# A change to a kernel

A Trainium2 kernel in raw Bass. Each change is traced through the code before it is run; then its result is given, and at the end why.

## The inputs

From the reference program:

~~~python
kernel_name = 'mk_vit_tower_d2_tok_img256_r4_f50cce'
~~~

The reference program's inputs, by name, type and shape:

~~~text
x: float32 [16, 3, 128, 128]
L0_tok_conv_w: float32 [64, 3, 16, 16]
L0_tok_conv_b: float32 [64]
L0_tok_ln_w: float32 [64]
L0_tok_ln_b: float32 [64]
L0_tok_qkv_w: float32 [192, 64]
L0_tok_qkv_b: float32 [192]
L0_tok_proj_w: float32 [64, 64]
L0_tok_proj_b: float32 [64]
L0_tok_ff_w1: float32 [256, 64]
L0_tok_ff_b1: float32 [256]
L0_tok_ff_w2: float32 [64, 256]
L0_tok_ff_b2: float32 [64]
L0_attn_ln_gamma: float32 [64]
L0_attn_ln_beta: float32 [64]
L0_attn_Wq: float32 [64, 64]
L0_attn_bq: float32 [64]
L0_attn_Wk: float32 [64, 64]
L0_attn_bk: float32 [64]
L0_attn_Wv: float32 [64, 64]
L0_attn_bv: float32 [64]
L0_attn_Wpos: float32 [64, 64]
L0_attn_u_bias: float32 [4, 16]
L0_attn_v_bias: float32 [4, 16]
L0_attn_Wout: float32 [64, 64]
L0_attn_bout: float32 [64]
L0_ffn_gate_w: float32 [64, 16]
L0_ffn_gate_b: float32 [16]
L0_ffn_w1: float32 [16, 64, 128]
L0_ffn_b1: float32 [16, 128]
L0_ffn_w2: float32 [16, 128, 64]
L0_ffn_b2: float32 [16, 64]
L0_ffn_gamma: float32 [64]
L0_ffn_beta: float32 [64]
L1_attn_w_qkv: float32 [192, 64]
L1_attn_w_proj: float32 [64, 64]
L1_attn_qn_w: float32 [2]
L1_attn_kn_w: float32 [2]
L1_ffn_ln1_w: float32 [64]
L1_ffn_ln2_w: float32 [64]
L1_ffn_wq: float32 [64, 64]
L1_ffn_wk: float32 [32, 64]
L1_ffn_wv: float32 [32, 64]
L1_ffn_wo: float32 [64, 64]
L1_ffn_router_w: float32 [8, 64]
L1_ffn_w1: float32 [8, 170, 64]
L1_ffn_w2: float32 [8, 64, 170]
L1_ffn_w3: float32 [8, 170, 64]
~~~

## The kernel

This version passes the check below. Parts that the changes do not touch are left out, as marked.

~~~python
from contextlib import ExitStack
import numpy as np
import concourse.bass as bass
from concourse import mybir
F32 = mybir.dt.float32
BF16 = mybir.dt.bfloat16
F32R = mybir.dt.float32r
U16 = mybir.dt.uint16
U32 = mybir.dt.uint32
ALU = mybir.AluOpType
ACT = mybir.ActivationFunctionType
AX = mybir.AxisListType
B, C, IMG, PATCH = 16, 3, 128, 16
D = 64
S = (IMG // PATCH) ** 2
NB = B // 2
NT = NB * S
NQ = NT // 128
KC = C * PATCH * PATCH // 128
FF = 256
E0, F0 = 16, 128
E1, F1 = 8, 170
H1ROWS = E1 * F1
# ... lines 24 to 31 stand in the diff
    "third": [("gate", 2 * E0), ("gate_b", E0), ("iota", E0), ("b2", 128), ("b1", E0), ("gamma", D), ("beta", D),
              ("wqk2", 256), ("wv2", 2 * D), ("wp2", 128), ("maskr", 8), ("maskg", 4), ("cols2", 4),
              ("wq3", 128), ("wqs3", 128), ("wk3", 128), ("wks3", 128), ("wv3", 2 * D), ("wo3", 128),
              ("rope_c", S), ("rope_s", S), ("router", 2 * E1)],
    "half": [("identb", 128), ("causal", 512), ("eye3", 2 * E0), ("sel1", 2 * H1ROWS)],
}
COL0 = ["conv_b", "ln_w", "ln_b", "ff_b1a", "ff_b1b", "ff_b2"]
COL1 = ["bq0", "bk0", "bv0", "bp0", "gamma1", "beta1", "bq1", "bk1", "bv1", "u1", "v1"]
# ... lines 40 to 46 stand in the diff
        sems = {}
        def sem(name):
            if name not in sems:
                sems[name] = ctx.enter_context(nc.semaphore(name))
            return sems[name]
        P = [ctx.enter_context(nc.psum_tensor(f"bank{i}", [128, 512], F32)) for i in range(8)]
        pos_scratch = nc.dram_tensor("pos_scratch", [2, NB // 2, 8, (S + 1) * S], F32, kind="Internal").ap()
        xt = sb("xt", [128, KC, 2 * NT])
        pk = {n: sb(f"pack_{n}", [128, width(n)], U16 if n == "half" else F32) for n in PACKS}
        w = {}
        for n, items in PACKS.items():
            at = 0
            for name, cols in items:
                w[name] = pk[n][:, at:at + cols].bitcast(BF16) if n == "half" else pk[n][:, at:at + cols]
                at += cols
        col = {}
        for base, names in (("cols0", COL0), ("cols1", COL1), ("cols2", COL2)):
            for i, name in enumerate(names):
                col[name] = w[base][:, i:i + 1]
        ident = w["ident"]
# ... lines 67 to 75 left out
            return sb(name, [128, NT])
        conv_t, xn0, h0_t, a0_t, h1_t, h2_t = (big(n) for n in ("conv_t", "xn0", "h0_t", "a0_t", "h1_t", "h2_t"))
        centred, xn = big("centred"), big("xn")
        hid = [sb(f"hid{i}", [128, NT]) for i in range(4)]
        pe_b = sb("pe_b", [128, S])
        stats = sb("stats", [128, 8, 6])
        mv = sb("mv", [128, 8, 2])
# ... lines 83 to 89 stand in the diff
        R = [sb(f"R{i}", [128, 512]) for i in range(2)]
        L = [qv_bd[:, 4 * i:4 * i + 4, :] for i in range(2)]
        cen_s = [sb(f"cen_s{i}", [128, 512]) for i in range(2)]
        prob = [sb(f"prob{i}", [128, 512]) for i in range(2)]
        prob_t = [sb(f"prob_t{i}", [128, 512]) for i in range(2)]
        rowmax = [sb(f"rowmax{i}", [128, 8]) for i in range(2)]
        rowsum = [sb(f"rowsum{i}", [128, 32]) for i in range(2)]
# ... lines 97 to 104 left out
        p_pos = sb("p_pos", [128, 4, S])
        pos_all = sb("pos_all", [128, 4, 8, S + 1])
        shifted_all = sb("shifted_all", [128, 4, 8, S])
        pos_sb = [pos_all[:, i] for i in range(4)]
        shifted = [shifted_all[:, i] for i in range(4)]
        xa_t, h2_n, h2_nb, h3_n, y_n, y_t, z_t = (big(n) for n in ("xa_t", "h2_n", "h2_nb", "h3_n", "y_n", "y_t", "z_t"))
# ... lines 111 to 159 left out
        attn1 = Attn(4, 1.0 / 8.0, V4, w["mask4"],
                     dict(q=4, k_psum=2, k=1, v_psum=1, v=2, keys=4, context=4, context_t=4, context_sb=1), shift=True)
        attn2 = Attn(8, 1.0 / np.sqrt(2.0), V32, w["maskr"],
                     dict(q=2, k=1, v_psum=1, v=4, context=NB, context_t=NB, context_sb=1), units=4 * NB)
        attn3 = Attn(4, 1.0 / 4.0, V4, w["mask4"],
                     dict(q=2, k=1, v_psum=1, v=2, keys=4, context=4, context_t=4, context_sb=1), causal=True)
        N32 = 4 * NB
# ... lines 167 to 173 stand in the diff
                     "egap", "gates", "gates3", "gates_turned", "gates3_turned", "gates_sb",
                     "up0", "gate_b0", "relu0", "hid0", "moe0_out", "z", "z_turned", "h4",
                     "xb_n", "xb_turned", "xb", "qk_psum", "sq", "ms", "root", "qk_n", "qk_turned",
                     "ops2", "ot", "ots", "on", "h5_psum", "h5", "xc_n", "xc_turned", "xc", "x_n",
                     "rope_psum", "rope_q", "x2_psum", "x2", "fin", "f_n", "f_turned", "f",
                     "gate1_psum", "shift1", "exp1", "gates1", "gates31", "gates1_turned", "gates1_sb",
                     "a1", "b1", "g1", "silu1", "hid1", "moe1_out", "o_sb", "o_turned", "out_ready"):
            sem(name)
        for n in range(2):
            for what in ("up", "gelu", "down"):
                sem(f"ffn{n}_{what}")
        s_x = [sem(f"patches{k}") for k in range(KC)]
        s_pos_out = [sem(f"pos_out{i}") for i in range(4)]
        s_pos_in = [sem(f"pos_in{i}") for i in range(4)]
        block = ctx.enter_context(nc.Block())
        @block.sync
        def _(sp):
# ... lines 191 to 196 stand in the diff
            sp.dma_start(w2_sb[:], moe0_w2).then_inc(sems["moe0_down"], 16)
            sp.dma_start(d1_sb[:], moe1_w2).then_inc(sems["moe1_down"], 16)
            sp.wait_ge(sems["conv"], 1)
            for h in range(2):
                sp.dma_start(raw0[64 * h:64 * h + 64, :], moe0_w1).then_inc(sems["moe0"], 16)
            for h in range(2):
                sp.dma_start(raw1[64 * h:64 * h + 64, 0:H1ROWS], moe1_w1).then_inc(sems["moe1"], 16)
                sp.dma_start(raw1[64 * h:64 * h + 64, H1ROWS:2 * H1ROWS], moe1_w3).then_inc(sems["moe1"], 16)
            for u in range(4):
                sp.wait_ge(sems["pos_sb"], u + 1)
                for h in range(2):
                    sp.dma_start(pos_scratch[h, u].rearrange("g (i t) -> i g t", t=S + 1),
                                 pos_sb[u][64 * h:64 * h + 64]).then_inc(s_pos_out[u], 16)
            for u in range(4):
                sp.wait_ge(s_pos_out[u], 32)
                for h in range(2):
                    sp.dma_start(shifted[u][64 * h:64 * h + 64],
                                 pos_scratch[h, u][:, S:].rearrange("g (i t) -> i g t", t=S)
                                 ).then_inc(s_pos_in[u], 16)
            sp.wait_ge(sems["out_ready"], 1)
            sp.dma_start(out, out_n[:]).then_inc(sems["out"], 16)
            sp.wait_ge(sems["out"], 16)
        @block.tensor
        def _(pe):
            mm = nc.tensor.matmul
            def turn(dst, src):
                for q in range(NQ):
                    last = nc.tensor.transpose(dst[:, 128 * q:128 * q + 128], src[:, 128 * q:128 * q + 128], ident)
                return last
            def ffn(n, src):
                banks = [P[i] for i in (2, 3, 4, 5)]
                for f in range(2):
                    for h in range(2):
                        lhs = w["up_lo" if h == 0 else "up_hi"][:, 128 * f:128 * f + 128]
                        mm(banks[2 * f + h][:], lhs, src[:], start=True, stop=True).then_inc(sems[f"ffn{n}_up"], 1)
                for f in range(2):
                    for h in range(2):
                        pe.wait_ge(sems[f"ffn{n}_gelu"], 2 * f + h + 1)
                        last = mm(P[7][64 * h:64 * h + 64, :], w["down"][:, D * f:D * f + D], hid[2 * f + h][:],
                                  start=(f == 0), stop=(f == 1))
                last.then_inc(sems[f"ffn{n}_down"], 1)
            def values(a, src, wv):
                for b in range(NB):
                    for o in range(2):
                        last = mm(P[7][64 * o:64 * o + 64, D * b:D * b + D], src[:, S * b:S * b + S],
                                  wv[:, D * o:D * o + D], start=True, stop=True)
                last.then_inc(a.s("v_psum"), 1)
            def context_t(a, u, images):
                a.wait(pe, "context", u + 1)
                for n, b in enumerate(images):
                    for h in range(2):
                        last = mm(P[6][64 * h:64 * h + 64, S * b:S * b + S], ctx_n[u % 2][:, D * n:D * n + D],
                                  ident[:, 64 * h:64 * h + 64], start=True, stop=True)
                last.then_inc(a.s("context_t"), 1)
            def turn_probs(a, u):
# ... lines 252 to 254 left out
                for x in range(4):
                    last = nc.tensor.transpose(P[2 + u % 2][:, 128 * x:128 * x + 128],
                                               prob[u % 2][:, 128 * x:128 * x + 128], ident)
                last.then_inc(a.s("turned"), 1)
            def attention(a):
                wide = 2 * (a.hd + 1)
                for step in range(a.units + 4):
                    u = step
                    if u < a.units:
# ... lines 264 to 268 left out
                        cols = 512 // a.per
                        for n in range(a.per):
                            if a.causal:
                                mm(P[u % 2][:, cols * n:cols * n + cols], identb, w["causal"][:, 0:cols],
                                   start=True, stop=False)
                            last = mm(P[u % 2][:, cols * n:cols * n + cols], q_bd[:, a.per * u + n, :],
                                      R[u % 2][:, cols * n:cols * n + cols], start=not a.causal, stop=True)
# ... lines 276 to 301 left out
            pe.wait_ge(sems["second"], 16)
            mm(P[6][:, 0:S], w["wpos"][0:64, :], w["pe_s"][0:64, :], start=True, stop=True).then_inc(sems["setup_pos"], 1)
            pe.wait_ge(sems["first"], 16)
            for k in range(KC):
                pe.wait_ge(s_x[k], 16)
                for h in range(2):
                    last = mm(P[0][64 * h:64 * h + 64, :], w["conv_w"][:, D * k:D * k + D],
                              xt[:, k, NT * h:NT * h + NT], start=(k == 0), stop=(k == KC - 1))
            last.then_inc(sems["conv"], 1)
            pe.wait_ge(sems["conv_t"], 1)
            turn(P[1], conv_t).then_inc(sems["conv_n"], 1)
# ... lines 313 to 318 stand in the diff
            mm(P[4][:], w["wq0"], a0_t[:], start=True, stop=True).then_inc(attn0.s("k_psum"), 1)
            mm(P[5][:], w["wk0"], a0_t[:], start=True, stop=True).then_inc(attn0.s("k_psum"), 1)
            values(attn0, a0_t, w["wv0"])
            attention(attn0)
            attn0.wait(pe, "context_sb", 2)
            mm(P[0][:], w["wp0"], ctx_t[:], start=True, stop=True).then_inc(sems["h1_psum"], 1)
            pe.wait_ge(sems["h1"], 1)
            ffn(1, h1_t)
# ... lines 327 to 360 left out
            for q in range(NQ):
                last = nc.tensor.transpose(P[6][0:32, 128 * q:128 * q + 128],
                                           gates[:, 2 * q:2 * q + 2, :].rearrange("p a b -> p (a b)"), ident)
# ... lines 364 to 405 left out
            for o in range(2):
                for q in range(NQ):
                    last = nc.tensor.transpose(P[4 + o][:, 128 * q:128 * q + 128], qk_n[:, q, o, :], ident)
                last.then_inc(sems["qk_turned"], 1)
            a = attn2
            for step in range(N32 + 7):
# ... lines 412 to 437 left out
                if 0 <= u < N32 and u % 4 == 3:
# ... lines 439 to 442 left out
                    for g in range(4):
                        last = nc.tensor.transpose(P[7][:, 128 * g:128 * g + 128],
                                                   out_ts[b % 2][:, 128 * g:128 * g + 128], ident)
# ... lines 446 to 499 left out
            pe.wait_ge(sems["o_sb"], 1)
            turn(P[0], o_t).then_inc(sems["o_turned"], 1)
        @block.scalar
        def _(act):
            ac = nc.scalar.activation
            def gelu(n):
                for i in range(4):
# ... lines 507 to 512 stand in the diff
                   ACT.Copy).then_inc(a.s("v"), 1)
            def attention(a, units):
                for step in range(units + 1):
                    u = step
                    if u < units:
                        a.wait(act, "centred", u + 1)
                        if u >= 2:
                            a.wait(act, "turned", u - 1)
                        ac(prob[u % 2][:], cen_s[u % 2][:], ACT.Exp, scale=a.scale).then_inc(a.s("probs"), 1)
                    u = step - 1
                    if 0 <= u < units:
# ... lines 524 to 526 left out
                        ac(prob_t[u % 2][:], P[2 + u % 2][:], ACT.Copy).then_inc(a.s("probs_t"), 1)
                        if units == N32 and u % 4 == 1 and u > 4:
                            gather(u // 4 - 1)
                if units == N32:
                    gather(NB - 1)
            def gather(b):
                attn2.wait(act, "mixed", 4 * b + 4)
# ... lines 534 to 543 stand in the diff
            ac(k_t[:], P[5][:], ACT.Identity, bias=col["bk0"]).then_inc(attn0.s("k"), 1)
            ac(q_bd[0:64, :, 0:64], heads(P[4][0:64, :], NB), ACT.Identity,
# ... lines 546 to 556 stand in the diff
            attn1.wait(act, "k_psum", 1)
            ac(qv_bd[0:64, :, 0:64], heads(P[4][0:64, :], NB), ACT.Identity,
               bias=bqv[0:64]).then_inc(attn1.s("q"), 1)
            ac(q_bd[0:64, :, 0:64], heads(P[4][0:64, :], NB), ACT.Identity,
               bias=bqu[0:64]).then_inc(attn1.s("q"), 1)
            attn1.wait(act, "k_psum", 2)
            ac(k_t[:], P[5][:], ACT.Identity, bias=col["bk1"]).then_inc(attn1.s("k"), 1)
            even_values(attn1)
            for u in range(4):
# ... lines 566 to 574 stand in the diff
            ac(egap[:], gap[:], ACT.Exp).then_inc(sems["egap"], 1)
            act.wait_ge(sems["gates_turned"], 1)
            ac(gates_t[:], P[6][0:32, :], ACT.Copy).then_inc(sems["gates_sb"], 1)
            UB = [P[0], P[1], P[5], P[6]]
            for i in range(2 * E0):
                act.wait_ge(sems["up0"], i + 1)
                if i >= 2:
# ... lines 582 to 587 stand in the diff
            for n in range(2):
                act.wait_ge(sems["qk_psum"], n + 1)
                ac(sq[:, 512 * n:512 * n + 512], P[2 + n][:], ACT.Square).then_inc(sems["sq"], 1)
            attn2.wait(act, "v_psum", 1)
            v_in = P[7][:].rearrange("p (b h g d) -> p b h g d", b=NB, h=2, d=2)
            v_out = V32.rearrange("p (b g) c -> p b g c", b=NB)
            for h in range(2):
# ... lines 595 to 618 stand in the diff
                if i >= 2:
                    act.wait_ge(sems["hid1"], i - 1)
                ac(relu_h[i % 2][0:rows, :], P[i % 2][0:rows, :], ACT.Silu).then_inc(sems["silu1"], 1)
            act.wait_ge(sems["moe1_out"], 1)
            ac(o_t[:], P[4][:], ACT.Copy).then_inc(sems["o_sb"], 1)
        @block.vector
        def _(dve):
            v = nc.vector
            steps = [0]
            def link(ins):
                steps[0] += 1
                ins.then_inc(sems["dve_step"], 1)
                dve.wait_ge(sems["dve_step"], steps[0])
            def link_all(ins):
                steps[0] += 1
                ins.then_inc(sems["dve_step"], 1)
            def moments(src):
                for g in range(8):
                    link_all(v.bn_stats(stats[:, g, :], src[:, D * g:D * g + D]))
                dve.wait_ge(sems["dve_step"], steps[0])
# ... lines 639 to 648 stand in the diff
                return v.tensor_tensor(heads(dst, 8), heads(centred[:], 8), over(r, D), ALU.mult)
            EPS = 1e-5
            def double_norm(src, dst, done, eps2):
                moments(src)
# ... lines 653 to 659 stand in the diff
                v.tensor_copy(a.V[64:128, :, a.hd + 1:2 * a.hd + 1],
                              P[7][64:128, :].rearrange("p (a b) -> p a b", b=a.hd)).then_inc(a.s("v"), 1)
            def centre_scores(a, u):
                a.wait(dve, "scores", u + 1)
                if u >= 2:
                    a.wait(dve, "probs", u - 1)
                src = P[u % 2][:]
                if a.shift:
                    dve.wait_ge(s_pos_in[u], 32)
                    src = cen_s[u % 2][:]
                    link(v.tensor_tensor(src, P[u % 2][:], shifted[u].rearrange("p g t -> p (g t)"), ALU.add))
                link(v.tensor_reduce(rowmax[u % 2][:], heads(src, 8), AX.X, ALU.max))
                v.tensor_tensor(heads(cen_s[u % 2][:], 8), heads(src, 8), over(rowmax[u % 2][:], S),
                                ALU.subtract).then_inc(a.s("centred"), 1)
            def normalise(a, u):
# ... lines 675 to 678 left out
                link(v.reciprocal(rowsum[u % 2][:, 0:8], o[:, :, a.hd]))
# ... lines 680 to 687 left out
            def one_hots(n, done):
# ... lines 689 to 691 left out
                dve.wait_ge(sems["dve_step"], steps[0])
                for k in range(2):
                    link_all(v.tensor_tensor(hot[k][:, :, 0:n], hot[k][:, :, 0:n], over(w12[:, :, k], n), ALU.mult))
                dve.wait_ge(sems["dve_step"], steps[0])
# ... lines 696 to 698 left out
            def split3(n, done):
# ... lines 700 to 703 left out
                link(v.tensor_copy(part(0), g))
                link(v.tensor_tensor(r, g, part(0), ALU.subtract))
                link(v.tensor_copy(part(1), r))
                v.tensor_tensor(part(2), r, part(1), ALU.subtract).then_inc(sems[done], 1)
            def split_x(src, ready, done):
# ... lines 709 to 712 left out
                dve.wait_ge(sems["dve_step"], steps[0])
                for h in range(2):
                    p, other = slice(64 * h, 64 * h + 64), slice(64 - 64 * h, 128 - 64 * h)
                    v.tensor_tensor(x_split[h][other, :], src[p, :], x_split[h][p, :].bitcast(F32),
                                    ALU.subtract).then_inc(sems[done], 1)
            dve.wait_ge(sems["second"], 16)
            dve.wait_ge(sems["setup_pos"], 1)
            v.tensor_tensor(p_pos[:], each(P[6][:, 0:S], 4), over(w["mask4"], S), ALU.mult).then_inc(sems["p_pos"], 1)
            dve.wait_ge(sems["conv_n"], 1)
# ... lines 722 to 728 stand in the diff
            v.scalar_tensor_tensor(out=heads(h0_t[:], NB), in0=heads(P[2][:], NB), scalar=col["ln_w"],
                                   in1=each(pe_b[:], NB), op0=ALU.mult, op1=ALU.add).then_inc(sems["h0"], 1)
            dve.wait_ge(sems["ffn0_down"], 1)
            v.tensor_scalar(a0_t[:], P[7][:], col["ff_b2"], None, ALU.add).then_inc(attn0.s("context_sb"), 1)
            dve.wait_ge(sems["zeros"], 5)
            attn0.wait(dve, "k_psum", 1)
            v.tensor_scalar(q_bd[64:128, :, 64:128], heads(P[4][64:128, :], NB), col["bq0"][64:128], None,
# ... lines 736 to 752 left out
                            ALU.add).then_inc(attn1.s("q"), 1)
            odd_values(attn1)
            attention(attn1)
            dve.wait_ge(sems["h3_psum"], 1)
            dve.wait_ge(sems["h2_nb"], 1)
            v.tensor_tensor(h3_n[:], P[0][:], h2_nb[:], ALU.add).then_inc(sems["h3"], 1)
            dve.wait_ge(sems["h3"], 1)
# ... lines 760 to 766 stand in the diff
            dve.wait_ge(sems["gate_psum"], 1)
            link(v.tensor_tensor(logit[:], P[7][:, 0:8 * E0].rearrange("p (g e) -> p g e", g=8),
                                 each(w["gate_b"], 8), ALU.add))
            for g in range(8):
                link_all(v.max(top8[:, g, :], logit[:, g, :]))
            dve.wait_ge(sems["dve_step"], steps[0])
            for g in range(8):
                link_all(v.max_index(top8i[:, g, :], top8[:, g, :], logit[:, g, :]))
            v.tensor_tensor(gap[:], top8[:, :, 1], top8[:, :, 0], ALU.subtract).then_inc(sems["gap"], 1)
            dve.wait_ge(sems["dve_step"], steps[0])
            link(v.tensor_copy(topf[:], top8i[:]))
            dve.wait_ge(sems["egap"], 1)
            link(v.tensor_scalar(wsum[:], egap[:], 1.0, None, ALU.add))
            link(v.reciprocal(w12[:, :, 0], wsum[:]))
            link(v.tensor_tensor(w12[:, :, 1], w12[:, :, 0], egap[:], ALU.mult))
            one_hots(E0, "gates")
            dve.wait_ge(sems["zeros"], 5)
            split3(E0, "gates3")
            dve.wait_ge(sems["gates3_turned"], 1)
            v.tensor_copy(gates_t3[:], P[5][:].bitcast(BF16)[:, 0:NT]).then_inc(sems["gates_sb"], 1)
            for i in range(2 * E0):
                dve.wait_ge(sems["relu0"], i + 1)
                dve.wait_ge(sems["gate_b0"], i + 1)
                v.tensor_tensor(gated[i % 4][:], P[2 + i % 2][:], relu_h[i % 2][:], ALU.mult).then_inc(sems["hid0"], 1)
            dve.wait_ge(sems["moe0_out"], 1)
            v.tensor_tensor(z_t[:], P[4][:], y_t[:], ALU.add).then_inc(sems["z"], 1)
            dve.wait_ge(sems["z_turned"], 1)
# ... lines 794 to 800 stand in the diff
            v.tensor_tensor(h4_n[:], centred[:], h3_nb[:], ALU.add).then_inc(sems["h4"], 1)
            dve.wait_ge(sems["h4"], 1)
# ... lines 803 to 809 stand in the diff
                pair = sq[:, 512 * n:512 * n + 512].rearrange("p (a d) -> p a d", d=2)
                link(v.tensor_tensor(qk_ms[:, 256 * n:256 * n + 256], pair[:, :, 0], pair[:, :, 1], ALU.add))
                v.tensor_scalar(qk_ms[:, 256 * n:256 * n + 256], qk_ms[:, 256 * n:256 * n + 256], 0.5, 1e-6,
                                ALU.mult, ALU.add).then_inc(sems["ms"], 1)
            attn2.wait(dve, "v_psum", 1)
            v_in = P[7][:].rearrange("p (b h g d) -> p b h g d", b=NB, h=2, d=2)
            v_out = V32.rearrange("p (b g) c -> p b g c", b=NB)
            for h in range(2):
                v.tensor_copy(v_out[64:128, :, :, 6 * h + 3:6 * h + 5], v_in[64:128, :, h]).then_inc(attn2.s("v"), 1)
            dve.wait_ge(sems["root"], 1)
            link(v.reciprocal(qk_ms, qk_r))
# ... lines 821 to 827 left out
            def normalise32(b):
# ... lines 829 to 834 left out
                for h in range(2):
                    p = slice(64 * h, 64 * h + 64)
                    of = o[p, :, 6 * h:6 * h + 6].rearrange("p a (o d) -> p a o d", o=2)
                    link_all(v.reciprocal(rs[p], of[:, :, :, 2]))
                dve.wait_ge(sems["dve_step"], steps[0])
# ... lines 840 to 851 left out
                if 0 <= u < N32 and u % 4 == 3:
                    normalise32(u // 4)
            dve.wait_ge(sems["h5_psum"], 1)
            v.tensor_tensor(h5_n[:], P[0][:], h4_n[:], ALU.add).then_inc(sems["h5"], 1)
            dve.wait_ge(sems["h5"], 1)
            moments(h5_n)
            link(v.tensor_scalar(rin[:, 8:16], mv[:, :, 1], EPS, None, ALU.add))
# ... lines 859 to 865 stand in the diff
                dve.wait_ge(sems["rope_psum"], i + 1)
                link_all(v.tensor_tensor(heads(rope[i], NB), heads(P[bank][:], NB),
                                         each(w["rope_c" if i % 2 == 0 else "rope_s"], NB), ALU.mult))
                if i == 1:
                    dve.wait_ge(sems["dve_step"], steps[0])
                    for h in range(2):
                        p = slice(64 * h, 64 * h + 64)
                        v.tensor_tensor(q_bd[p, :, 64 * h:64 * h + 64], heads(rope[0][p, :], NB),
                                        heads(rope[1][p, :], NB), ALU.add).then_inc(attn3.s("q"), 1)
            dve.wait_ge(sems["dve_step"], steps[0])
            v.tensor_tensor(k_t[:], rope[2], rope[3], ALU.add).then_inc(attn3.s("k"), 1)
            odd_values(attn3)
            attention(attn3)
            dve.wait_ge(sems["x2_psum"], 1)
            dve.wait_ge(sems["x_n"], 1)
            v.tensor_tensor(x2_n[:], P[0][:], x_n[:], ALU.add).then_inc(sems["x2"], 1)
# ... lines 882 to 891 stand in the diff
            lg = P[7][:, 0:8 * E1].rearrange("p (g e) -> p g e", g=8)
            link(v.tensor_reduce(gap[:], lg, AX.X, ALU.max))
            v.tensor_tensor(logit[:, :, 0:E1], lg, over(gap[:], E1), ALU.subtract).then_inc(sems["shift1"], 1)
            dve.wait_ge(sems["exp1"], 1)
            link(v.tensor_reduce(wsum[:], resid[:, :, 0:E1], AX.X, ALU.add))
            link(v.reciprocal(gap[:], wsum[:]))
            link(v.tensor_tensor(logit[:, :, 0:E1], resid[:, :, 0:E1], over(gap[:], E1), ALU.mult))
            for g in range(8):
                link_all(v.max(top8[:, g, :], logit[:, g, 0:E1]))
            dve.wait_ge(sems["dve_step"], steps[0])
            for g in range(8):
                link_all(v.max_index(top8i[:, g, :], top8[:, g, :], logit[:, g, 0:E1]))
            link_all(v.tensor_tensor(wsum[:], top8[:, :, 0], top8[:, :, 1], ALU.add))
            dve.wait_ge(sems["dve_step"], steps[0])
            link_all(v.tensor_copy(topf[:], top8i[:]))
            link(v.tensor_scalar(wsum[:], wsum[:], 1e-9, None, ALU.add))
# ... lines 908 to 914 stand in the diff
            for i in range(2 * T1):
                rows = min(128, H1ROWS - 128 * (i // 2))
                dve.wait_ge(sems["silu1"], i + 1)
                dve.wait_ge(sems["b1"], i + 1)
                link(v.tensor_tensor(relu_h[i % 2][0:rows, :], P[2 + i % 2][0:rows, :], relu_h[i % 2][0:rows, :],
                                     ALU.mult))
                dve.wait_ge(sems["g1"], i + 1)
                v.tensor_tensor(gated[i % 4][0:rows, :], P[5 + i % 2][0:rows, :], relu_h[i % 2][0:rows, :],
                                ALU.mult).then_inc(sems["hid1"], 1)
            dve.wait_ge(sems["o_turned"], 1)
            dve.wait_ge(sems["fin"], 1)
            v.tensor_tensor(out_n[:], P[0][:], fin_n[:], ALU.add).then_inc(sems["out_ready"], 1)
# ... lines 927 to 938 stand in the diff
                    if u == 0:
                        a.wait(pool, "k", 1)
                    if u >= 2:
                        a.wait(pool, "scores", u - 1)
                    for n in range(a.per):
                        b = a.per * u + n
                        ins = g.tensor_tensor(
                            R[u % 2][:, 512 // a.per * n:512 // a.per * (n + 1)].rearrange("p (h j) -> p h j", j=S),
                            each(k_t[:, S * b:S * b + S], a.H), over(a.mask, S), ALU.mult)
                    ins.then_inc(a.s("keys"), 1)
            def split_weights(raw, split, loaded, n, done):
                pool.wait_ge(sems[loaded], n)
                for h in range(2):
                    p = slice(64 * h, 64 * h + 64)
                    g.tensor_copy(split[h][p, :], raw[p, :]).then_inc(sems[done], 1)
                pool.wait_ge(sems[done], 2)
                for h in range(2):
                    p = slice(64 * h, 64 * h + 64)
# ... lines 957 to 963 stand in the diff
            pool.wait_ge(sems["zeros"], 3)
            g.memset(V0[0:64, :, 8:9], 1.0).then_inc(sems["zeros"], 1)
            g.memset(V0[64:128, :, 17:18], 1.0).then_inc(sems["zeros"], 1)
# ... lines 967 to 974 stand in the diff
            pool.wait_ge(sems["ones"], 5)
            g.memset(V4[0:64, :, 16:17], 1.0).then_inc(sems["ones"], 1)
            g.memset(V4[64:128, :, 33:34], 1.0).then_inc(sems["ones"], 1)
            pool.wait_ge(sems["ones"], 7)
            keys(attn0)
            attn0.wait(pool, "keys", attn0.units)
            split_weights(raw0, w1_split, "moe0", 32, "w1_split")
# ... lines 982 to 993 stand in the diff
            split_weights(raw1, u_split, "moe1", 64, "u_split")
            g.memset(V32, 0.0).then_inc(sems["moe_zeros"], 1)
            pool.wait_ge(sems["moe_zeros"], 2)
            for h in range(2):
# ... lines 998 to 1005 stand in the diff
                if b >= 2:
                    attn2.wait(pool, "scores", 4 * (b - 1))
                g.tensor_tensor(heads(R[b % 2][:], 8), each(k_t[:, S * b:S * b + S], 8), over(w["maskr"], S),
# ... lines 1009 to 1020 stand in the diff
    out[:k, :n] = a
    out[k:, n:] = a
    return out
def rows128(a):
    out = np.zeros((128, a.shape[1]), a.dtype)
    out[:a.shape[0]] = a
    return out
# ... lines 1028 to 1037 left out
def lay_out(a):
# ... lines 1039 to 1041 left out
    patches = np.ascontiguousarray(x.transpose(1, 3, 5, 0, 2, 4)).reshape(KC, 128, 2 * NT)
    i, pos = angles(D, S)
    div = np.exp(-np.log(f(10000.0)) * i / f(D)).astype(f)
    pe = np.zeros((S, D), f)
    pe[:, 0::2], pe[:, 1::2] = np.sin(pos * div), np.cos(pos * div)
    div1 = np.exp(i * f(-np.log(10000.0) / D)).astype(f)
    pe1 = np.zeros((S, D), f)
# ... lines 1049 to 1052 left out
    def column(*cols):
        return np.stack([twice(x.reshape(-1, 1))[:, 0] if x.size == D else x.reshape(-1) for x in cols], axis=1)
    def pad(m, n):
        return np.concatenate([m, np.zeros((128, n - m.shape[1]), m.dtype)], axis=1)
    qkv = a["L0_tok_qkv_w"].T
    qkv_b = a["L0_tok_qkv_b"]
    ffup = a["L0_tok_ff_w1"].T
    zero = np.zeros((D, FF), f)
    ffb = a["L0_tok_ff_b1"]
    qn, kn = (np.tile(a[f"L1_attn_{n}n_w"], D // 2) for n in "qk")
    first = {
        "conv_w": a["L0_tok_conv_w"].reshape(D, KC, 128).transpose(2, 1, 0).reshape(128, KC * D),
        "ident": np.eye(128, dtype=f),
# ... lines 1066 to 1071 stand in the diff
    second = {
        "wq0": block_diagonal(qkv[:, :D]), "wk0": block_diagonal(qkv[:, D:2 * D]),
        "wv0": value_weights(qkv[:, 2 * D:], 8), "wp0": block_diagonal(a["L0_tok_proj_w"].T),
        "cols1": pad(column(qkv_b[:D], qkv_b[D:2 * D], qkv_b[2 * D:], a["L0_tok_proj_b"], a["L0_attn_ln_gamma"],
                            a["L0_attn_ln_beta"], a["L0_attn_bq"], a["L0_attn_bk"], a["L0_attn_bv"],
                            a["L0_attn_u_bias"].reshape(-1), a["L0_attn_v_bias"].reshape(-1)), 16),
        "mask8": mask(8, c // 8), "mask4": mask(4, c // 16),
# ... lines 1079 to 1088 left out
    fr = np.outer(np.arange(S, dtype=f), inv)
# ... lines 1090 to 1093 left out
    third = {
# ... lines 1095 to 1108 left out
    key = np.arange(512) % S
    query = np.arange(128) % S
    sel1 = np.zeros((128, 2, H1ROWS), f)
    eye3 = np.zeros((128, 2 * E0), f)
# ... lines 1113 to 1119 left out
    def packed(name, parts):
        got = [parts[n] for n, _ in PACKS[name]]
        assert [g.shape[1] for g in got] == [n for _, n in PACKS[name]], name
        return np.ascontiguousarray(np.concatenate(got, axis=1))
    def hidden(wt):
        return np.ascontiguousarray(wt.reshape(H1ROWS, D).T)
    w2 = np.zeros((T1 * 128, D), f)
# ... lines 1127 to 1133 stand in the diff
        "moe1_w1": hidden(a["L1_ffn_w1"]), "moe1_w3": hidden(a["L1_ffn_w3"]),
        "moe1_w2": np.ascontiguousarray(w2.reshape(T1, 128, D).transpose(1, 0, 2)).reshape(128, T1 * D),
    }
def kernel(**inputs):
    import concourse.bacc as bacc
    from concourse.bass_utils import run_bass_kernel_spmd
    arrays = lay_out(inputs)
# ... lines 1141 to 1144 left out
    tower_program(nc, **args, out=out)
    r = run_bass_kernel_spmd(nc, [{f"in_{n}": x for n, x in arrays.items()}], core_ids=[0])
    got = r.results[0]["out_tokens"]
    return np.ascontiguousarray(got.reshape(2, S, NQ, 2, D).transpose(3, 2, 0, 1, 4)).reshape(B, S, D)
~~~

## The check

Each version is built for the chip and then run in the instruction-level simulator with its race detector on. The run must end, and the outputs must be finite and agree with the reference within bounds. A version can fail by a data race, a semaphore race, a deadlock, NaN or inf, wrong values, a read of memory that it has not written, or a refusal by the build. The simulator fills memory that was never written with NaN and refuses most reads of bytes that still belong to an earlier tile.

## Change 1, to the kernel above

~~~diff
--- before.py
+++ after.py
@@ -24,8 +24,8 @@
 T1 = -(-H1ROWS // 128)
 NEG = -1e30
 PACKS = {
-    "first": [("conv_w", KC * D), ("ident", 128), ("cols0", 8), ("pe_t", S), ("up_lo", FF), ("up_hi", FF),
-              ("down", 2 * D)],
+    "first": [("conv_w", KC * D), ("ident", 128), ("cols0", 8), ("pe_t", S)],
+    "ffn": [("up_lo", FF), ("up_hi", FF), ("down", 2 * D)],
     "second": [("wq0", 128), ("wk0", 128), ("wv0", 2 * D), ("wp0", 128), ("cols1", 16), ("mask8", 8),
                ("mask4", 4), ("wpos", 128), ("pe_s", S), ("wq1", 128), ("wk1", 128), ("wv1", 2 * D),
                ("wo1", 128), ("bout", D)],
@@ -40,7 +40,7 @@
 COL2 = ["qn", "kn", "ln1", "ln2"]
 def width(pack):
     return sum(n for _, n in PACKS[pack])
-def tower_program(nc, patches, first, second, third, half_consts, moe0_w1, moe0_w2, moe1_w1, moe1_w3, moe1_w2, out):
+def tower_program(nc, patches, first, ffn_w, second, third, half_consts, moe0_w1, moe0_w2, moe1_w1, moe1_w3, moe1_w2, out):
     with ExitStack() as ctx:
         def sb(name, shape, dt=F32):
             return ctx.enter_context(nc.sbuf_tensor(name, shape, dt))
@@ -83,7 +83,9 @@
         rin = sb("rin", [128, 16])
         rout = sb("rout", [128, 16])
         msq = sb("msq", [128, 8])
-        minus_half = sb("minus_half", [128, 16])
+        root_sb = sb("root_sb", [128, 16])
+        one = sb("one", [128, 1])
+        scrap = sb("scrap", [128, 24])
         q_bd = sb("q_bd", [128, NB, 128])
         qv_bd = sb("qv_bd", [128, NB, 128])
         k_t = big("k_t")
@@ -167,7 +169,7 @@
         for name in ("conv", "conv_t", "conv_n", "n0", "xn0_turned", "h0", "pe_b", "setup_pos", "p_pos", "bias1",
                      "zeros", "ones", "moe_zeros", "w1_split", "u_split", "moe0_down", "moe1_down", "x0_high", "x0_split", "x1_high",
                      "x1_split", "half_m",
-                     "dve_step", "act_step", "pool_step", "rin", "rout", "first", "second", "third", "halfw",
+                     "dve_step", "act_step", "pool_step", "rin", "rout", "one", "first", "ffn_w", "second", "third", "halfw",
                      "moe0", "moe1", "out",
                      "h1_psum", "h1", "h2", "h2_turned", "h2_n", "h2_nb", "xa_n", "xa_turned", "xa",
                      "pos_psum", "pos_sb", "h3_psum", "h3", "h3_nb", "y_n", "y_turned", "y", "gate_psum", "gap",
@@ -191,6 +193,7 @@
             sp.dma_start(pk["first"][:], first).then_inc(sems["first"], 16)
             for k in range(KC):
                 sp.dma_start(xt[:, k, :], patches[k]).then_inc(s_x[k], 16)
+            sp.dma_start(pk["ffn"][:], ffn_w).then_inc(sems["ffn_w"], 16)
             sp.dma_start(pk["second"][:], second).then_inc(sems["second"], 16)
             sp.dma_start(pk["third"][:], third).then_inc(sems["third"], 16)
             sp.dma_start(pk["half"][:], half_consts).then_inc(sems["halfw"], 16)
@@ -313,6 +316,7 @@
             pe.wait_ge(sems["n0"], 1)
             turn(P[2], xn0).then_inc(sems["xn0_turned"], 1)
             pe.wait_ge(sems["h0"], 1)
+            pe.wait_ge(sems["ffn_w"], 16)
             ffn(0, h0_t)
             pe.wait_ge(sems["ffn0_down"], 1)
             attn0.wait(pe, "context_sb", 1)
@@ -507,6 +511,16 @@
                     act.wait_ge(sems[f"ffn{n}_up"], i + 1)
                     ac(hid[i][:], P[2 + i][:], ACT.Gelu_apprx_tanh,
                        bias=col["ff_b1a" if i < 2 else "ff_b1b"]).then_inc(sems[f"ffn{n}_gelu"], 1)
+            roots, loads = [0], [0]
+            def load_table(function):
+                loads[0] += 1
+                ac(scrap[:, loads[0]:loads[0] + 1], one[:], function)
+            def root(cols=8, then=None):
+                roots[0] += 1
+                act.wait_ge(sems["rin"], roots[0])
+                ac(root_sb[:, 0:cols], rin[:, 0:cols], ACT.Sqrt).then_inc(sems["rout"], 1)
+                if then is not None:
+                    load_table(then)
             def even_values(a):
                 a.wait(act, "v_psum", 1)
                 ac(a.V[0:64, :, 0:a.hd], P[7][0:64, :].rearrange("p (a b) -> p a b", b=a.hd),
@@ -534,10 +548,14 @@
                 if b >= 2:
                     act.wait_ge(sems["on"], b - 1)
                 ac(out_ts[b % 2][:], P[4 + b % 2][:], ACT.Copy).then_inc(sems["ots"], 1)
+            act.wait_ge(sems["one"], 1)
+            load_table(ACT.Sqrt)
             act.wait_ge(sems["first"], 16)
             act.wait_ge(sems["conv"], 1)
             ac(conv_t[:], P[0][:], ACT.Identity, bias=col["conv_b"]).then_inc(sems["conv_t"], 1)
+            root(then=ACT.Gelu_apprx_tanh)
             gelu(0)
+            load_table(ACT.Exp)
             act.wait_ge(sems["second"], 16)
             act.wait_ge(sems["zeros"], 5)
             attn0.wait(act, "k_psum", 2)
@@ -546,11 +564,14 @@
                bias=col["bq0"][0:64]).then_inc(attn0.s("q"), 1)
             even_values(attn0)
             attention(attn0, attn0.units)
+            load_table(ACT.Gelu_apprx_tanh)
             attn0.wait(act, "context_t", attn0.units)
             ac(ctx_t[:], P[6][:], ACT.Identity, bias=col["bv0"]).then_inc(attn0.s("context_sb"), 1)
             gelu(1)
+            load_table(ACT.Sqrt)
             act.wait_ge(sems["h2_turned"], 1)
             ac(h2_n[:], P[0][:], ACT.Copy).then_inc(sems["h2_n"], 1)
+            root(then=ACT.Exp)
             act.wait_ge(sems["xa_turned"], 1)
             ac(xa_t[:], P[1][:], ACT.Identity, bias=col["beta1"], scale=col["gamma1"]).then_inc(sems["xa"], 1)
             act.wait_ge(sems["bias1"], 2)
@@ -566,9 +587,11 @@
                 act.wait_ge(sems["pos_psum"], u + 1)
                 ac(pos_sb[u][:, :, 1:S + 1], heads(P[2 + u % 2][:], 8), ACT.Copy).then_inc(sems["pos_sb"], 1)
             attention(attn1, attn1.units)
+            load_table(ACT.Sqrt)
             attn1.wait(act, "context_t", attn1.units)
             ac(ctx_t[:], P[6][:], ACT.Identity, bias=col["bv1"]).then_inc(attn1.s("context_sb"), 1)
             act.wait_ge(sems["third"], 16)
+            root(then=ACT.Exp)
             act.wait_ge(sems["y_turned"], 1)
             ac(y_t[:], P[1][:], ACT.Copy).then_inc(sems["y"], 1)
             act.wait_ge(sems["gap"], 1)
@@ -582,6 +605,9 @@
                     act.wait_ge(sems["hid0"], i - 1)
                 ac(relu_h[i % 2][:], UB[i % 4][:], ACT.Relu,
                    bias=w["b1"][:, i // 2:i // 2 + 1]).then_inc(sems["relu0"], 1)
+            load_table(ACT.Sqrt)
+            root()
+            root()
             act.wait_ge(sems["moe_zeros"], 6)
             act.wait_ge(sems["xb_turned"], 1)
             ac(xb_t[:], P[1][:], ACT.Copy).then_inc(sems["xb"], 1)
@@ -595,24 +621,30 @@
                 ac(v_out[0:64, :, :, 6 * h:6 * h + 2], v_in[0:64, :, h], ACT.Copy).then_inc(attn2.s("v"), 1)
             act.wait_ge(sems["ms"], 2)
             ac(qk_r, qk_ms, ACT.Sqrt).then_inc(sems["root"], 1)
+            load_table(ACT.Exp)
             act.wait_ge(sems["qk_turned"], 1)
             ac(q_bd[0:64, :, 0:64], heads(P[4][0:64, :], NB), ACT.Copy,
                scale=col["qn"][0:64]).then_inc(attn2.s("q"), 1)
             act.wait_ge(sems["qk_turned"], 2)
             ac(k_t[:], P[5][:], ACT.Copy, scale=col["kn"]).then_inc(attn2.s("k"), 1)
             attention(attn2, N32)
+            load_table(ACT.Sqrt)
             attn2.wait(act, "context_t", NB)
             ac(ctx_t[:], P[6][:], ACT.Copy).then_inc(attn2.s("context_sb"), 1)
+            root(16, then=ACT.Exp)
             act.wait_ge(sems["xc_turned"], 1)
             ac(xc_t[:], P[1][:], ACT.Copy, scale=col["ln1"]).then_inc(sems["xc"], 1)
             even_values(attn3)
             attention(attn3, attn3.units)
+            load_table(ACT.Sqrt)
             attn3.wait(act, "context_t", attn3.units)
             ac(ctx_t[:], P[6][:], ACT.Copy).then_inc(attn3.s("context_sb"), 1)
+            root(then=ACT.Exp)
             act.wait_ge(sems["f_turned"], 1)
             ac(f_t[:], P[1][:], ACT.Copy, scale=col["ln2"]).then_inc(sems["f"], 1)
             act.wait_ge(sems["shift1"], 1)
             ac(resid[:, :, 0:E1], logit[:, :, 0:E1], ACT.Exp).then_inc(sems["exp1"], 1)
+            load_table(ACT.Silu)
             for i in range(2 * T1):
                 rows = min(128, H1ROWS - 128 * (i // 2))
                 act.wait_ge(sems["a1"], i + 1)
@@ -639,10 +671,11 @@
                 for g in range(8):
                     link_all(v.bn_aggr(mv[:, g, :], stats[:, g, :]))
                 dve.wait_ge(sems["dve_step"], steps[0])
-            powers = [0]
-            def root(n):
-                powers[0] += 1
-                dve.wait_ge(sems["rout"], powers[0])
+            roots = [0]
+            def root(cols=8):
+                roots[0] += 1
+                dve.wait_ge(sems["rout"], roots[0])
+                link(v.reciprocal(rout[:, 0:cols], root_sb[:, 0:cols]))
             def centre(src):
                 link(v.tensor_tensor(heads(centred[:], 8), heads(src, 8), over(mv[:, :, 0], D), ALU.subtract))
             def scaled(dst, r):
@@ -653,7 +686,7 @@
                 v.tensor_scalar(rin[:, 0:8], mv[:, :, 1], 1.0 + eps2, EPS * eps2, ALU.mult,
                                 ALU.add).then_inc(sems["rin"], 1)
                 centre(src)
-                root(1)
+                root()
                 scaled(dst, rout[:, 0:8]).then_inc(done, 1)
             def odd_values(a):
                 a.wait(dve, "v_psum", 1)
@@ -722,7 +755,7 @@
             moments(P[1])
             v.tensor_scalar(rin[:, 0:8], mv[:, :, 1], EPS, None, ALU.add).then_inc(sems["rin"], 1)
             centre(P[1][:])
-            root(1)
+            root()
             scaled(xn0[:], rout[:, 0:8]).then_inc(sems["n0"], 1)
             dve.wait_ge(sems["xn0_turned"], 1)
             dve.wait_ge(sems["pe_b"], 1)
@@ -760,7 +793,7 @@
             moments(h3_n)
             v.tensor_scalar(rin[:, 0:8], mv[:, :, 1], EPS, None, ALU.add).then_inc(sems["rin"], 1)
             centre(h3_n[:])
-            root(1)
+            root()
             scaled(y_n[:], rout[:, 0:8]).then_inc(sems["y_n"], 1)
             split_x(y_t, "y", "x0_split")
             dve.wait_ge(sems["third"], 16)
@@ -794,7 +827,7 @@
             moments(P[0])
             v.tensor_scalar(rin[:, 0:8], mv[:, :, 1], EPS, None, ALU.add).then_inc(sems["rin"], 1)
             centre(P[0][:])
-            root(1)
+            root()
             link(scaled(xn[:], rout[:, 0:8]))
             link(v.tensor_tensor(heads(centred[:], 8), heads(xn[:], 8), each(w["gamma"], 8), ALU.mult))
             dve.wait_ge(sems["h3_nb"], 1)
@@ -803,7 +836,7 @@
             moments(h4_n)
             v.tensor_scalar(rin[:, 0:8], mv[:, :, 1], EPS, None, ALU.add).then_inc(sems["rin"], 1)
             centre(h4_n[:])
-            root(1)
+            root()
             scaled(xn[:], rout[:, 0:8]).then_inc(sems["xb_n"], 1)
             for n in range(2):
                 dve.wait_ge(sems["sq"], n + 1)
@@ -859,7 +892,7 @@
             v.tensor_scalar(rin[:, 0:8], mv[:, :, 1], 1.0 + 1e-6, EPS * 1e-6, ALU.mult,
                             ALU.add).then_inc(sems["rin"], 1)
             centre(h5_n[:])
-            root(1)
+            root(16)
             scaled(xn[:], rout[:, 0:8]).then_inc(sems["xc_n"], 1)
             scaled(x_n[:], rout[:, 8:16]).then_inc(sems["x_n"], 1)
             for i, bank in enumerate((4, 5, 2, 3)):
@@ -882,10 +915,9 @@
             dve.wait_ge(sems["x2"], 1)
             moments(x2_n)
             link(v.tensor_tensor(msq[:], mv[:, :, 0], mv[:, :, 0], ALU.mult))
-            link(v.scalar_tensor_tensor(out=rin[:, 0:8], in0=mv[:, :, 1], scalar=1e-6, in1=msq[:], op0=ALU.add,
-                                        op1=ALU.add))
-            v.tensor_copy(rin[:, 8:16], rin[:, 0:8]).then_inc(sems["rin"], 1)
-            root(1)
+            v.scalar_tensor_tensor(out=rin[:, 0:8], in0=mv[:, :, 1], scalar=1e-6, in1=msq[:], op0=ALU.add,
+                                   op1=ALU.add).then_inc(sems["rin"], 1)
+            root()
             v.tensor_tensor(heads(xn[:], 8), heads(x2_n[:], 8), over(rout[:, 0:8], D), ALU.mult).then_inc(sems["f_n"], 1)
             split_x(f_t, "f", "x1_split")
             dve.wait_ge(sems["gate1_psum"], 1)
@@ -908,7 +940,7 @@
             link(v.reciprocal(gap[:], wsum[:]))
             link(v.tensor_tensor(w12[:], top8[:, :, 0:2], over(gap[:], 2), ALU.mult))
             one_hots(E1, "gates1")
-            dve.wait_ge(sems["half_m"], 2)
+            dve.wait_ge(sems["half_m"], 1)
             split3(E1, "gates31")
             dve.wait_ge(sems["gates1_turned"], 1)
             v.tensor_copy(gates_t3[:], P[7][:].bitcast(BF16)[:, 0:NT]).then_inc(sems["gates1_sb"], 1)
@@ -927,12 +959,6 @@
         @block.gpsimd
         def _(pool):
             g = nc.gpsimd
-            n_pow = [0]
-            def power(cols):
-                n_pow[0] += 1
-                pool.wait_ge(sems["rin"], n_pow[0])
-                g.tensor_tensor(rout[:, 0:cols], rin[:, 0:cols], minus_half[:, 0:cols],
-                                ALU.pow).then_inc(sems["rout"], 1)
             def keys(a):
                 cols = S * a.per
                 for u in range(a.units):
@@ -957,7 +983,7 @@
                     g.tensor_tensor(split[1 - h][p, :], raw[p, :], split[h][p, :].bitcast(F32),
                                     ALU.subtract).then_inc(sems[done], 1)
                 pool.wait_ge(sems[done], 4)
-            g.memset(minus_half[:], -0.5).then_inc(sems["half_m"], 1)
+            g.memset(one[:], 1.0).then_inc(sems["one"], 1)
             g.memset(q_bd[:], 0.0).then_inc(sems["zeros"], 1)
             g.memset(V0[:], 0.0).then_inc(sems["zeros"], 1)
             g.memset(qv_bd[:], 0.0).then_inc(sems["zeros"], 1)
@@ -967,8 +993,6 @@
             pool.wait_ge(sems["zeros"], 5)
             pool.wait_ge(sems["first"], 16)
             g.tensor_scalar(pe_b[:], w["pe_t"], col["ln_b"], None, ALU.add).then_inc(sems["pe_b"], 1)
-            pool.wait_ge(sems["half_m"], 1)
-            power(8)
             g.memset(V4[:], 0.0).then_inc(sems["ones"], 1)
             for i in range(4):
                 g.memset(pos_sb[i], 0.0).then_inc(sems["ones"], 1)
@@ -982,12 +1006,10 @@
             pool.wait_ge(sems["second"], 16)
             g.tensor_tensor(bqv[:], col["bq1"], col["v1"], ALU.add).then_inc(sems["bias1"], 1)
             g.tensor_tensor(bqu[:], col["bq1"], col["u1"], ALU.add).then_inc(sems["bias1"], 1)
-            power(8)
             pool.wait_ge(sems["h2_n"], 1)
             g.tensor_tensor(heads(h2_nb[:], 8), heads(h2_n[:], 8), each(w["bout"], 8), ALU.add).then_inc(sems["h2_nb"], 1)
             keys(attn1)
             g.memset(gates3[:], 0.0).then_inc(sems["moe_zeros"], 1)
-            power(8)
             pool.wait_ge(sems["third"], 16)
             g.tensor_tensor(heads(h3_nb[:], 8), heads(h3_n[:], 8), each(w["beta"], 8), ALU.add).then_inc(sems["h3_nb"], 1)
             pool.wait_ge(sems["h3_nb"], 1)
@@ -998,8 +1020,6 @@
                 g.memset(V32[0:64, :, 6 * h + 2:6 * h + 3], 1.0).then_inc(sems["moe_zeros"], 1)
                 g.memset(V32[64:128, :, 6 * h + 5:6 * h + 6], 1.0).then_inc(sems["moe_zeros"], 1)
             pool.wait_ge(sems["moe_zeros"], 6)
-            power(8)
-            power(8)
             attn2.wait(pool, "k", 1)
             attn2.wait(pool, "q", 2)
             for b in range(NB):
@@ -1009,12 +1029,10 @@
                                 ALU.mult).then_inc(sems["ops2"], 1)
                 g.tensor_tensor(L[b % 2], each(q_bd[:, b, :], 4), over(w["maskg"], 128),
                                 ALU.mult).then_inc(sems["ops2"], 1)
-            power(16)
             keys(attn3)
             pool.wait_ge(sems["x2"], 1)
             g.tensor_tensor(fin_n[:], x2_n[:], h5_n[:], ALU.add).then_inc(sems["fin"], 1)
             g.memset(gates3[:], 0.0).then_inc(sems["half_m"], 1)
-            power(16)
 def block_diagonal(a):
     k, n = a.shape
     out = np.zeros((2 * k, 2 * n), a.dtype)
@@ -1066,6 +1084,8 @@
         "cols0": pad(column(a["L0_tok_conv_b"], a["L0_tok_ln_w"], a["L0_tok_ln_b"], ffb[:128], ffb[128:],
                             a["L0_tok_ff_b2"]), 8),
         "pe_t": twice(pe.T),
+    }
+    ffn_w = {
         "up_lo": np.concatenate([ffup, zero]), "up_hi": np.concatenate([zero, ffup]),
         "down": a["L0_tok_ff_w2"].T.reshape(2, 128, D).transpose(1, 0, 2).reshape(128, 2 * D),
     }
@@ -1127,7 +1147,7 @@
     w2[:H1ROWS] = a["L1_ffn_w2"].transpose(0, 2, 1).reshape(H1ROWS, D)
     return {
         "patches": patches,
-        "first": packed("first", first), "second": packed("second", second), "third": packed("third", third),
+        "first": packed("first", first), "ffn_w": packed("ffn", ffn_w), "second": packed("second", second), "third": packed("third", third),
         "half_consts": np.ascontiguousarray(packed("half", half).view(np.uint16)[:, 1::2]),
         "moe0_w1": np.ascontiguousarray(a["L0_ffn_w1"].transpose(1, 0, 2)).reshape(D, E0 * F0),
         "moe0_w2": np.ascontiguousarray(a["L0_ffn_w2"].transpose(1, 0, 2)).reshape(F0, E0 * D),
~~~

### Trace

1. Hunks in order.
- PACKS: `up_lo`, `up_hi` and `down` move from "first" to a new pack "ffn". `tower_program` gains `ffn_w`.
- SBUF: `minus_half` is dropped; `root_sb` [128,16], `one` [128,1] and `scrap` [128,24] are added.
- Semaphores `one` and `ffn_w` are added.
- SP: one more DMA, `pk["ffn"]`, after the patches.
- PE: `pe.wait_ge(sems["ffn_w"], 16)` before `ffn(0, h0_t)`.
- ACT: `load_table` and `root` are defined, then placed through the program; ACT now increments `rout`.
- DVE: `root` waits for `rout` and takes a reciprocal of `root_sb` into `rout`; the last norm writes only `rin[:, 0:8]`.
- DVE: the `half_m` threshold goes from 2 to 1.
- Pool: `power` and its seven calls are removed, with `wait half_m 1`; the memset of `minus_half` becomes the memset of `one`.
- Host: `ffn_w` is packed.

2. New pack. Its columns are 256+256+128, and the host dictionary holds the same three names in `PACKS` order of lookup. The DMA into `pk["ffn"]` adds 16 to `ffn_w`, and PE waits for 16 before the first matmul on `up_lo`. `ffn(1, ...)` comes later on PE. ACT's `ff_b1a` and DVE's `ff_b2` stay in `cols0`, which belongs to "first". Closed by the PE wait.

3. Count of roots. DVE: xn0, `double_norm` (xa), y, z, xb, xc with 16 columns, f: seven. ACT: `root(then=Gelu)`, after `h2_n`, after `third`, two after the relu loop, `root(16)`, one after attn3: seven, with 16 in sixth place on both sides. `rin` reaches n at DVE's n-th increment, and ACT waits for n.

4. Can `root_sb` be overwritten while DVE reads it? ACT's write n+1 waits for `rin` n+1. DVE issues that increment after `link(v.reciprocal(...))` of trip n, and `link` waits for the reciprocal's completion. `rin` itself is rewritten by DVE only after `rout` n, which ACT raises when its Sqrt of `rin` completes. Both directions are ordered. The sixth trip has `rin[:, 8:16]` linked before the increment, so all 16 columns are present; the seventh reads 8 columns on both engines.

5. `load_table`. Calls: Sqrt, Gelu, Exp, Gelu, Sqrt, Exp, Sqrt, Exp, Sqrt, Exp, Sqrt, Exp, Sqrt, Exp, Silu: 15. The last writes `scrap[:, 15:16]`, inside 24 columns. Its input `one` is filled by Pool, and ACT waits for `one` >= 1 before the first call. Nothing reads `scrap`. Each function is an ordinary activation on SBUF operands.

6. Does ACT block in a cycle? Root 1 needs `rin` 1, hence `conv_n`, hence `conv_t`, which ACT raised just before. Root 2 follows `h2_n`, and DVE's norm of h2 needs nothing later from ACT on the printed lines. Root 3 follows attn1's `context_sb` 2, which feeds `h3_psum`. Roots 4 and 5 follow all relu trips; z needs `moe0_out`, and xb needs `h3_nb` from Pool. Root 7 follows attn3's `context_sb`. No cycle appears.

7. `half_m`. Old increments: `minus_half` memset and the last `gates3` memset, so 2. Now only the `gates3` memset raises it, so 1 is the right threshold. That memset stands after Pool's `x2` wait.

8. Removed Pool calls: each carried `pool.wait_ge(sems["rin"], n)`. What did each wait order?
- Call 1 stood before the `V4` and `pos_sb` memsets. Whether either shares bytes with another tensor is decided on lines not printed.
- Call 2 stood before `pool.wait_ge(sems["h2_n"], 1)`, a wait of its own, which still guards the read of `h2_n`.
- Calls 4 and 5 are followed by attn2 `k` and `q` waits, which come after xb on the DVE chain.
- Call 6 is followed by `keys(attn3)`, whose u == 0 waits for `k`.
- Call 7 was Pool's last instruction.

9. Call 3 stood between `g.memset(gates3[:], 0.0)` and `pool.wait_ge(sems["third"], 16)`. The next instruction is `g.tensor_tensor(heads(h3_nb[:], 8), heads(h3_n[:], 8), each(w["beta"], 8), ALU.add)`. Who orders its read of `h3_n`? The writer is DVE: `v.tensor_tensor(h3_n[:], P[0][:], h2_nb[:], ALU.add).then_inc(sems["h3"], 1)`. DVE then waits for `h3`, runs `moments(h3_n)` and raises `rin` to 3. The old `power(8)` made Pool wait for that 3. Now Pool waits only for `third`, a DMA of constants.

10. Does an earlier wait in Pool's queue imply it? Before the read is `keys(attn1)`. With H = 4 and 512 columns, `per` is 2 and there are 4 units. The trips wait: u = 0 for `k` >= 1; u = 1 nothing; u = 2 for `scores` >= 1; u = 3 for `scores` >= 2. So Pool leaves after the second unit's scores. `h3_n` needs `h3_psum`, which needs ctx_t after all four units, the softmax, the context turns and the projection. `h2_n` >= 1 is earlier still. The hunk shows `gates3`, `third` and the h3_nb line as neighbours, so no hidden wait lies between them.

11. Run by hand: Pool issues unit 3's keys after scores 2, clears `gates3`, finds `third` at 16 and starts reading `h3_n`. DVE still has centring and normalising for the last units to do. `h3_n` is its own tensor from `big`, with no earlier writer printed, so the read also meets the NaN fill, and `h3_nb` enters `h4_n`. The Trainium skill, in its architecture overview, says engines run in parallel and meet only through semaphores; none joins this pair.

12. Weighing. The `h3_n` read on Pool and the `h3_n` write on DVE have no order between them in either direction; that fault holds on every schedule. Its likely value is NaN, a consequence of the same missing wait, so an unwritten-read or NaN report is the alternative form. The other new accesses close. Expected: the race detector reports `h3_n`, Pool against DVE.

Verdict before the run: it fails with a data race (chance of passing: 4 in 100).

### Result

The version read memory that it had not written, or went out of bounds.

~~~text
RuntimeError: Attempt to read data for sbuf tensor h3_n (id: 71) accessed memory that's uninitialized
~~~

## Trying a fix

Steps 9 to 11 found this fault: the uninitialized `h3_n` (id: 71) is read by Pool's `h3_nb` add after removed call 3. The repair must order that read after DVE's write; `h3` >= 1 does so directly. No other removed call needs replacing on printed lines.

~~~diff
--- before.py
+++ after.py
@@ -1012,4 +1012,5 @@
             g.memset(gates3[:], 0.0).then_inc(sems["moe_zeros"], 1)
             pool.wait_ge(sems["third"], 16)
+            pool.wait_ge(sems["h3"], 1)
             g.tensor_tensor(heads(h3_nb[:], 8), heads(h3_n[:], 8), each(w["beta"], 8), ALU.add).then_inc(sems["h3_nb"], 1)
             pool.wait_ge(sems["h3_nb"], 1)
~~~

DVE's add raises `h3` on completion, so Pool reads a full `h3_n`, and the later split and `V32` memset again follow attn1. No cycle arises: `h3` needs `h2_nb` and attn1's keys, both earlier in Pool's queue, and the removed `rin` 3 wait was no weaker. What remains is a second fault on left-out lines or in the Sqrt and reciprocal accuracy; neither looks likely. Chance of passing: 88 in 100.

The patched version failed with a data race.

~~~text
RaceCondition: Single-core race (core 0)
WRITE(gates3) without proper synchronization with prior op WRITE(gates3) which is Pool instruction #43, but this WRITE is only synchronized with Pool instructions through #42.
Prior Instruction I-3277 :  PL Memset out=[dt.bfloat16@gates3_set:[[512, 128], [1, 512]]] mode=Const constant=0  update:S[moe_zeros]++1
Current Instruction I-2516 : DVE TensorCopy wait:S[zeros]>=5 out=[dt.bfloat16@gates3_set:[[512, 128], [128, 4], [1, 32]]] in=[dt.float32@gates_set:[[128, 128], [1, 128]]]  update:S[dve_step]++1
~~~

### A second try, on top of the first

The first fault is gone: no `h3_n` read is reported. Another fault, hidden by it, now shows. Pool instruction #43 is the bfloat16 memset of `gates3` that raises `moe_zeros`; DVE's I-2516 is `link(v.tensor_copy(part(0), g))` in `split3(E0, "gates3")`. It waits only for `zeros` >= 5, and its other ties to Pool reach #42, likely the last product of `keys(attn1)`. Formerly `power(8)` call 3 followed the memset and raised `rout`, which DVE awaited. Change 1 deletes that call and lets ACT raise `rout`, so the clearing write may land after the split. The repair needs Pool's completion on DVE: `moe_zeros` >= 1, right before the split. The E1 split already has `half_m`; ACT's wait for `moe_zeros` 6 before `xb` covers DVE's `V32` writes through `v_psum`.

~~~diff
--- before.py
+++ after.py
@@ -815,4 +815,5 @@
             one_hots(E0, "gates")
             dve.wait_ge(sems["zeros"], 5)
+            dve.wait_ge(sems["moe_zeros"], 1)
             split3(E0, "gates3")
             dve.wait_ge(sems["gates3_turned"], 1)
~~~

The first `moe_zeros` increment is the `gates3` memset itself, and Pool's later increments follow it in its queue, so a threshold of 1 counts the right event. The memset needs nothing from this DVE stretch, so no cycle arises. Later `rout` ties from Pool appear replaced by `h3_nb`, `ops2`, `keys`, `half_m` and `fin`; the remaining risk is a shared buffer or wait on left-out lines. Chance of passing: 86 in 100.

The patched version passed the check.

The run confirms both waits together under the check; the wait for `h3` alone did not pass in the first try, the wait for `moe_zeros` was never run alone, and the patched version was not run on a chip. The patch cures both faults and keeps the roots on ACT. The first try's "a second fault on left-out lines" was wrong: the missing order lay on printed lines, in call 3's `rout` increment.

## Why change 1 failed

The deciding rule, from the Trainium skill's architecture overview, is that engines run in parallel and are ordered only through semaphores.

In the passing kernel the third `power(8)` protected both places. Its `pool.wait_ge(sems["rin"], n_pow[0])` held Pool back until DVE had written `h3_n`, and its `rout` increment told DVE that Pool's work ahead of it, the clearing of `gates3` included, was done. An increment on a compute instruction orders the compute work that its engine issued up to it, and whatever that engine had itself waited for. ACT had waited for nothing that follows the clearing of `gates3`, so once ACT raised `rout`, the same count on DVE no longer covered that memset.

A chip could be harmed too: `h3_nb` could be built from stale SBUF bytes and added into `h4_n`, and nothing would keep a late clearing write off the split gates.

The trace in hindsight. Steps 9 to 11 found the real pair. Step 12 went wrong in forecasting "the race detector reports `h3_n`" and treating an unwritten read as the alternative form. Step 11 already held what was needed: no earlier writer is printed, DVE still has the last units to do, and the check refuses never-written bytes, so the read itself stops the run.

Step 8 asked only which waits left Pool, not what Pool's `rout` increments had ordered for DVE. In the passing kernel `g.memset(gates3[:], 0.0)` stood ahead of `power(8)` in Pool's queue, and DVE's `root(1)` for `y_n` waited for the third `rout` before `split3(E0, "gates3")`. The first try's run reported that pair as a race, so step 12's "The other new accesses close" was false. Step 6 also names a count wrongly: `attn1` is declared with `context_sb=1`, so its `context_sb` reaches 1, not 2; nothing turned on it. The patched version adds `dve.wait_ge(sems["moe_zeros"], 1)` before the split and passes.

To carry over. When work moves off an engine, list both the waits that its removed calls made and the increments that others waited on, and check which buffers each had ordered. If an unordered read comes before the SBUF tensor's only write in the simulated run, and is one that the simulator refuses on unwritten bytes, as Pool's add here, expect the unwritten-read refusal rather than a race report.
